# A change to a kernel

A Trainium2 kernel in raw Bass. Each change is traced through the code before it is run; then its result is given, and at the end why.

## The inputs

From the reference program:

~~~python
kernel_name = 'mk_conv_attn_hybrid_d4_conv_nchw128_r4_6cc230'
~~~

The reference program's inputs, by name, type and shape:

~~~text
x: float32 [32, 32, 16, 16]
L0_conv_g: float32 [32]
L0_conv_w_qkv: float32 [384, 32]
L0_conv_mem_kv: float32 [2, 4, 32, 4]
L0_conv_w_out: float32 [32, 128]
L0_conv_b_out: float32 [32]
L1_conv_weight_comp: float32 [32, 169]
L1_conv_kpe: float32 [1, 1, 51, 51]
L2_attn_v_matrix: float32 [4, 8, 1, 32, 32]
L2_attn_q_matrix: float32 [4, 8, 1, 32, 32]
L2_ffn_router_w: float32 [32, 8]
L2_ffn_router_b: float32 [8]
L2_ffn_expert_w: float32 [8, 32, 32]
L2_ffn_expert_b: float32 [8, 32]
L3_attn_Wq: float32 [32, 32]
L3_attn_bq: float32 [32]
L3_attn_Wk: float32 [32, 32]
L3_attn_bk: float32 [32]
L3_attn_Wv: float32 [32, 32]
L3_attn_bv: float32 [32]
L3_attn_Wu: float32 [32, 64]
L3_attn_bu: float32 [64]
L3_attn_pos_w: float32 [1023]
L3_attn_ln_gamma: float32 [64]
L3_attn_ln_beta: float32 [64]
L3_attn_Wf: float32 [64, 32]
L3_attn_bf: float32 [32]
L3_ffn_ffn_w1: float32 [33, 19, 32, 128]
L3_ffn_ffn_b1: float32 [33, 19, 128]
L3_ffn_ffn_w2: float32 [33, 19, 128, 32]
L3_ffn_ffn_b2: float32 [33, 19, 32]
L3_ffn_wq: float32 [33, 19, 32, 32]
L3_ffn_wk: float32 [33, 19, 32, 32]
L3_ffn_wv: float32 [33, 19, 32, 32]
L3_ffn_wo: float32 [33, 19, 32, 32]
L3_ffn_attn_mask: bool [33, 19]
L3_ffn_ffn_mask: bool [33, 19]
~~~

## The kernel

This version passes the check below. Parts that the changes do not touch are left out, as marked.

~~~python
import concourse.bass as bass
import numpy as np
from concourse import mybir
from contextlib import ExitStack
F32 = mybir.dt.float32
BF16 = mybir.dt.bfloat16
I32 = mybir.dt.int32
ALU = mybir.AluOpType
ACT = mybir.ActivationFunctionType
AXX = mybir.AxisListType.X
B, C, H, W = 32, 32, 16, 16
N = H * W
# ... lines 13 to 15 left out
CH = 512
NCH = COLS // CH
# ... lines 18 to 39 left out
                       sq[:, g * N + q * NQ:g * N + (q + 1) * NQ], start=first, stop=final)
    return mm
SPREAD_SETS = ((0, 0, G // 2), (4, G // 2, G))
BANKS_FREE = NCH // 2
GH = G // 2
MEAN_BANK = (0, 1, 4, 5)
VAR_BANK = (6, 7)
def spread_rows(pe, m, spread):
    for bank, g0, g1 in SPREAD_SETS:
        for g in range(g0, g1):
            for q in range(QN):
                mm = pe.matmul(m.ps[:, bank + q, (g - g0) * NQ:(g - g0 + 1) * NQ],
                               m.scatter[32 * q:32 * q + 32, g, :], m.rstd[32 * q:32 * q + 32, 0:NQ],
                               start=True, stop=True)
        mm.then_inc(spread, 1)
def spread_chunk(m, k):
# ... lines 56 to 61 stand in the diff
    t = m.lasting if what is None else what
    for _ in range(n):
        pe.matmul(m.ps[:, bank, :], t[:, 0:128], t[:, 0:CH], start=True, stop=True)
def token_norm(m, sem, name, parts, outs, eps, mean_w, gamma=None, ready=None):
    n = len(parts)
    mean_ready = sem(name + "_mean_ready")
    centred = sem(name + "_centred")
    squared = sem(name + "_squared")
    var_ready = sem(name + "_var_ready")
    std_ready = sem(name + "_std_ready")
    inverted = sem(name + "_inverted")
    spread = sem(name + "_spread")
    scaled = sem(name + "_scaled")
    shifted = sem(name + "_shifted")
    ps = m.ps
    sq = [m.tmpA, m.tmpB]
# ... lines 78 to 119 left out
    def run_act(act):
        act.activation(m.warm[:, :], m.eps[0:1, 0:1], ACT.Sqrt)
        def deviation(half):
            act.wait_ge(var_ready, half + 1)
            act.activation(m.rstd[:, (2 + half) * NQ:(3 + half) * NQ], ps[:, VAR_BANK[half], 0:NQ], ACT.Sqrt, bias=eps,
# ... lines 125 to 139 left out
    norm.pe, norm.dve, norm.act, norm.done = run_pe, run_dve, run_act, scaled
    norm.shifted = shifted
    return norm
def linear_attention(nc, m, sem, d):
# ... lines 144 to 195 left out
    added = sem("la_added")
    W2_BANKS = ((6, 30, 32), (4, 0, 15), (5, 15, 30))
    def rows_of(j):
        return slice(32 * j, 32 * j + 32)
    def tokens(u):
        return slice(u * 128, (u + 1) * 128)
# ... lines 202 to 221 left out
    with nc.Block() as block:
# ... lines 223 to 354 left out
        def _(dve):
            own = sem("la_dve")
            for g in range(G):
                c = slice(g * N, (g + 1) * N)
# ... lines 359 to 361 left out
            for g in range(BY_ACT, G):
                c = slice(g * N, (g + 1) * N)
# ... lines 364 to 380 left out
            for k in range(NCH):
                c = slice(k * CH, (k + 1) * CH)
# ... lines 383 to 404 left out
            def invert_sums(u):
                dve.wait_ge(qexp_done, u + 1)
                dve.tensor_reduce(by_head(q_stat(m.qsum, u)), q_unit(u), AXX, ALU.add).then_inc(qsum_ready, 1)
                dve.wait_ge(qsum_ready, u + 1)
                dve.reciprocal(q_stat(m.qinv, u), q_stat(m.qsum, u)).then_inc(qinv_ready, 1)
            def sum_context(n):
                bank, b0, b1 = W2_BANKS[n]
                dve.wait_ge(w2_ready, n + 1)
                dve.tensor_tensor(m.w2sum[:, b0:b1, :], ps[:, bank, 0:(b1 - b0) * 33].rearrange("p (b c) -> p b c", c=33),
                                  m.kmem[:, b0:b1, :], ALU.add).then_inc(w2_summed, 1)
# ... lines 415 to 448 left out
            for k in range(NCH):
                c = slice(k * CH, (k + 1) * CH)
                dve.wait_ge(out_ready, k + 1)
                dve.scalar_tensor_tensor(m.x[:, c], ps[:, k, :], m.bout[:, 0:1], m.x[:, c],
                                         ALU.add, ALU.add).then_inc(added, 1)
        @block.scalar
        def _(act):
            for g in range(BY_ACT):
                c = slice(g * N, (g + 1) * N)
# ... lines 458 to 463 left out
            def copy_values(u):
                i = u % RND
                act.activation(m.vtok1[u][:, :, :, 0:C],
                               ps[:, 4:8, i * 128:(i + 1) * 128].rearrange("p j (h c) -> p j h c", h=HEADS),
                               ACT.Copy).then_inc(v_copied, 1)
# ... lines 469 to 475 left out
            def copy_queries(u):
                act.wait_ge(qt_ready, u + 1)
                act.activation(qf_unit(u), turned_queries(u), ACT.Copy).then_inc(qt_copied, 1)
# ... lines 479 to 528 left out
        def _(pool):
# ... lines 530 to 558 left out
            for half in range(2):
                g = slice(half * G // 2, (half + 1) * G // 2)
# ... lines 561 to 569 left out
def peripheral_convolution(nc, m, sem, d):
# ... lines 571 to 588 left out
    added = sem("cv_added")
# ... lines 590 to 608 left out
    with nc.Block() as block:
# ... lines 610 to 618 left out
        def _(pe):
# ... lines 620 to 623 left out
            for q in range(NCH):
                pe.wait_ge(norm.done, 2 * (q + 1))
# ... lines 626 to 653 left out
            for ci in range(C // 4):
                if ci == 1:
                    pe.wait_ge(turned_copied, 2)
                for step, half in (("own", 0), ("shared", 0), ("shared", 1), ("own", 1)):
                    for cc in range(4):
# ... lines 659 to 665 left out
                        else:
                            cols = slice(half * HR * W, (half + 1) * HR * W)
# ... lines 668 to 682 left out
        def _(act):
            norm.act(act)
            for q in range(NCH):
                act.wait_ge(yt_ready, q + 1)
                act.activation(zt[:, :].rearrange("p (s g x) -> p g s x", s=S, g=G)[:, 2 * q:2 * q + 2],
                               ps[:, q, :].rearrange("p (g s x) -> p g s x", g=2, s=S),
                               ACT.Copy).then_inc(yt_copied, 1)
            for w in made_by[0]:
                act.wait_ge(t_ready, w + 1)
                act.activation(T[:, order[w][0], :], ps[:, w % 4, :], ACT.Copy).then_inc(t_copied_a, 1)
            def copy_out(ci):
                act.wait_ge(out_ready, ci + 1)
                act.activation(m.co[:, ci, :], ps[:, (4 + ci) % 8, 0:N],
                               ACT.Copy).then_inc(out_copied, 1)
            copy_out(0)
            for ci in range(C // 4):
                if ci < LAST:
                    copy_out(ci + 1)
                act.wait_ge(token_ready, ci + 1)
                if ci < LAST:
                    act.activation(token[:, :, :, 4 * ci:4 * ci + 4],
                                   ps[:, (4 + ci) % 8, N:2 * N].rearrange("p (s cc b) -> p s b cc", s=S, cc=4),
                                   ACT.Copy).then_inc(token_copied_a, 1)
                else:
                    act.activation(token_part(ci, 0), by_image(token_half(ci, 0)), ACT.Copy).then_inc(token_copied_a, 1)
# ... lines 708 to 714 stand in the diff
            norm.dve(dve)
            dve.wait_ge(turned, 1)
            dve.tensor_copy(m.kmat[:, :, :].rearrange("p s n -> p (s n)"), ps[:, 4, :]).then_inc(turned_copied, 1)
            dve.wait_ge(turned_copied, 1)
            for w in made_by[1]:
                t = order[w][0]
                half, y = source(t)
                dve.wait_ge(t_ready, w + 1)
                dve.tensor_tensor(T[:, t, :].rearrange("p (c x) -> p c x", c=C),
                                  ps[:, w % 4, :].rearrange("p (c x) -> p c x", c=C),
                                  m.kmat[:, half, None, y * W:(y + 1) * W].broadcast_to([128, C, W]),
                                  ALU.add).then_inc(t_copied_v, 1)
            dve.wait_ge(turned, 2)
            dve.tensor_copy(m.relt[:, :, :].rearrange("p s n -> p (s n)"), ps[:, 5, :]).then_inc(turned_copied, 1)
            prepare(dve, m, made)
            dve.wait_ge(token_ready, LAST + 1)
            dve.tensor_copy(token_part(LAST, 1), by_image(token_half(LAST, 1))).then_inc(token_copied_v, 1)
            for k in range(NCH):
                c = slice(k * CH, (k + 1) * CH)
                dve.wait_ge(back_ready, k + 1)
                dve.tensor_tensor(m.x[:, c], m.x[:, c], ps[:, 4 + k, :], ALU.add).then_inc(added, 1)
def linear_transformer(nc, m, sem):
# ... lines 737 to 757 left out
    added = sem("lt_added")
    def group(j):
        return slice(32 * j, 32 * j + 32)
# ... lines 761 to 776 left out
    with nc.Block() as block:
        @block.tensor
        def _(pe):
            norm.pe(pe)
            for q in range(NCH):
                pe.wait_ge(norm.done, max(q + 1, BANKS_FREE))
# ... lines 783 to 834 left out
                                mm = pe.matmul(ps[:, 4 + i, q * 32:(q + 1) * 32], four(m.ai, i, q), m.ident32[group(i), :],
                                               start=True, stop=True)
                    elif L == 1:
                        mm = crossed(4, m.ac, m.wc)
                    else:
                        mm = crossed(4, m.ai, m.wi)
                    mm.then_inc(v_ready, 1)
            pe.wait_ge(a_by_c, J * LAYERS)
            crossed(0, m.wc, m.ac).then_inc(w_ready, 1)
            pe.wait_ge(w_kept, J)
            for k in range(NCH):
                for h in range(2):
                    g = 2 * k + h
                    mm = pe.matmul(ps[:, 4 + k, h * N:(h + 1) * N], m.wbd[:, g, :], m.z[:, g * N:(g + 1) * N],
                                   start=True, stop=True)
                mm.then_inc(out_ready, 1)
# ... lines 851 to 857 stand in the diff
            mine = (2, 3)
            def keep(out, at, sem_):
                dve.tensor_copy(out, at).then_inc(sem_, 1)
            norm.dve(dve)
            for hf in range(2):
                dve.wait_ge(g_ready, hf + 1)
                for j in mine:
                    keep(*first_gram(j, hf), g_kept)
            for L in range(LAYERS):
                dve.wait_ge(p_ready, L + 1)
                keep(*low_or_high(0, 1), p_low)
                keep(*low_or_high(1, 1), p_high)
                dve.wait_ge(m_ready, L + 1)
                if L < LAYERS - 1:
                    for j in mine:
                        dve.tensor_scalar(blocks(m.ai, j), a_from(j), 1.0 / (N * ZHEADS), None, ALU.mult)                            .then_inc(a_by_i, 1)
# ... lines 874 to 891 left out
            for k in range(NCH):
                c = slice(k * CH, (k + 1) * CH)
                dve.wait_ge(out_ready, k + 1)
                dve.tensor_tensor(m.x[:, c], m.x[:, c], ps[:, 4 + k, :], ALU.add).then_inc(added, 1)
        @block.scalar
        def _(act):
            mine = (0, 1)
            def keep(out, at, sem_):
                act.activation(out, at, ACT.Copy).then_inc(sem_, 1)
            norm.act(act)
            for q in range(NCH):
                act.wait_ge(zt_ready, q + 1)
                act.activation(zt[:, q * CH:(q + 1) * CH], ps[:, q, :], ACT.Copy).then_inc(zt_copied, 1)
# ... lines 905 to 908 left out
            for L in range(LAYERS):
# ... lines 910 to 913 left out
                if L < LAYERS - 1:
                    for j in mine:
                        act.activation(blocks(m.ai, j), a_from(j), ACT.Copy, scale=1.0 / (N * ZHEADS)).then_inc(a_by_i, 1)
                for j in mine:
                    act.activation(m.ac[group(j), :], ps[group(j), 4 + j, 0:G * 32], ACT.Copy,
# ... lines 919 to 937 left out
def mixture_of_experts(nc, m, sem):
# ... lines 939 to 952 left out
    added = sem("me_added")
# ... lines 954 to 962 left out
    with nc.Block() as block:
        @block.tensor
        def _(pe):
            norm.pe(pe)
            for t in range(G * S):
                if t % 4 == 0:
                    pe.wait_ge(norm.done, BANKS_FREE if t < 8 else NCH)
# ... lines 970 to 980 left out
            def gate(w):
# ... lines 982 to 990 left out
            for w in range(J):
                gate(w)
            keep_busy(pe, m, 6, 6)
            turn_gates(1)
            for q in range(NW // J):
                for w in range(J * (q + 1), min(J * (q + 2), NW)):
                    gate(w)
                k, grp, _ = steps_of[J * q]
                if grp == 0:
                    if k == 1:
                        pe.wait_ge(gt_copied, 2)
                    if k >= 2:
                        pe.wait_ge(added, k - 1)
# ... lines 1004 to 1012 left out
        def _(sp):
            for half in range(2):
                part = slice(half * COLS // 2, (half + 1) * COLS // 2)
                sp.wait_ge(norm.done, NCH // 2 * (half + 1))
# ... lines 1017 to 1020 left out
        def add(dve, k):
            c = slice(k * CH, (k + 1) * CH)
            dve.wait_ge(out_ready, 2 * (k + 1))
            dve.tensor_tensor(m.x[:, c], m.x[:, c], ps[:, 6 + k % 2, :], ALU.add).then_inc(added, 1)
        @block.vector
        def _(dve):
# ... lines 1027 to 1034 left out
            def choose_experts(half):
# ... lines 1036 to 1041 left out
                step(dve.tensor_tensor(l, ps[:, (0, 5)[half], 0:HT * E].rearrange("p (t e) -> p t e", e=E),
                                       m.rb[:, None, :].broadcast_to(bc), ALU.add))
# ... lines 1044 to 1049 left out
                step(dve.scalar_tensor_tensor(k, one, -3.0e38, l, ALU.mult, ALU.add))
# ... lines 1051 to 1055 left out
                step(dve.tensor_tensor(sel, sel, one, ALU.add))
                dve.wait_ge(exp_done, half + 1)
                step(dve.tensor_tensor(sel, sel, lots(m.elg, half), ALU.mult))
                step(dve.tensor_reduce(place, sel, AXX, ALU.add))
                step(dve.reciprocal(share, place))
                tiles = slice(8 * half, 8 * half + 8)
# ... lines 1062 to 1072 left out
            for w in range(NW):
# ... lines 1074 to 1078 left out
                    dve.wait_ge(out_ready, (w - GZ) // J + 1)
                dve.tensor_tensor(m.gz[:, w % GZ, :], m.zrep[:, j, k * CH:(k + 1) * CH], ps[:, w % GATE_BANKS, :],
                                  ALU.mult).then_inc(gated, 1)
                if w % E == E - 1 and k >= 1:
                    add(dve, k - 1)
            add(dve, NCH - 1)
        @block.scalar
        def _(act):
            norm.act(act)
            for half in range(2):
                act.wait_ge(differences, half + 1)
                act.activation(lots(m.elg, half), lots(m.lg, half), ACT.Exp).then_inc(exp_done, 1)
            for half in range(2):
                act.wait_ge(gt_ready, half + 1)
                act.activation(m.gt[:, half * 1024:(half + 1) * 1024], turned_gates(half),
                               ACT.Copy).then_inc(gt_copied, 1)
# ... lines 1095 to 1101 stand in the diff
    z = m.z
    vm = m.vm
    vtok = m.tmpA
    exact = [m.tmpB, m.rstd]
    q, k_ = exact
    projected = sem("sa_projected")
    silu_done = sem("sa_silu_done")
    q_masked = sem("sa_q_masked")
    v_ready = sem("sa_v_ready")
    v_biased = sem("sa_v_biased")
    v_done = sem("sa_v_done")
    v_zeroed = sem("sa_v_zeroed")
    v_spread = sem("sa_v_spread")
    scores_ready = sem("sa_scores_ready")
    causal_done = sem("sa_causal_done")
    below_squared = sem("sa_below_squared")
# ... lines 1118 to 1126 left out
    def rows_of(j):
        return slice(32 * j, 32 * j + 32)
# ... lines 1129 to 1131 left out
    with nc.Block() as block:
        @block.tensor
        def _(pe):
            norm.pe(pe)
            for x in range(2):
                for k in range(NCH):
                    if x == 0:
                        pe.wait_ge(norm.done, max(k + 1, BANKS_FREE))
# ... lines 1140 to 1173 left out
            def values(u0):
                g, h, _ = order[u0]
                if u0 % UG == 0:
                    if g == 0:
                        pe.wait_ge(v_biased, NCH)
                        for s in range(S):
                            position(0, s)
                    pe.wait_ge(v_spread, AH if g < 2 else 2 * AH)
                pe.wait_ge(act_done, u0 // 2 + 1)
                for s in range(S):
                    at = 0 if s == 0 else N
                    for k in range(2):
                        for u in (u0, u0 + 1):
                            j = 2 * order[u][2] + k
                            mm = pe.matmul(ps[rows_of(j), 6 + g % 2, s * 128:N], vm[:, (2 * g + s) * J + j, h, :],
                                           m.att[:, u % SLOTS, k, at:at + N - s * 128],
                                           start=(h == 0 and s == 0), stop=(h == AH - 1 and s == S - 1))
                            if k == 1 and s == S - 1:
                                mm.then_inc(pv_ready, 1)
                if g + 1 < G and u0 % UG >= UG - 2 * S:
                    position(g + 1, u0 % UG // 2 - S)
            for u in range(0, NU + LAG, 2):
# ... lines 1196 to 1200 left out
                if u >= LAG:
                    values(u - LAG)
        @block.vector
        def _(dve):
            norm.dve(dve)
            def mask_queries(k, h):
                if h == 0:
                    dve.wait_ge(silu_done, k + 1)
                c = slice(k * CH, (k + 1) * CH)
# ... lines 1210 to 1217 left out
            for k in range(NCH):
                dve.wait_ge(v_ready, k + 1)
                dve.tensor_tensor(vtok[:, k * CH:(k + 1) * CH].rearrange("p (a d) -> p a d", d=32),
                                  ps[:, NCH + k, :].rearrange("p (a d) -> p a d", d=32),
                                  m.bv[:, None, :].broadcast_to([128, 16, 32]), ALU.add).then_inc(v_biased, 1)
# ... lines 1223 to 1239 left out
        def _(act):
            norm.act(act)
            for x in range(2):
                for k in range(NCH):
                    c = slice(k * CH, (k + 1) * CH)
# ... lines 1245 to 1247 left out
            def silu_values(k):
                c = slice(k * CH, (k + 1) * CH)
# ... lines 1250 to 1257 left out
            def spread_values(first, end):
                act.wait_ge(v_done, end)
                t = slice(4 * J * first, 4 * J * end)
                for h in range(AH):
                    c = slice(AHD * h, AHD * (h + 1))
                    act.activation(vm[:, t, h, c], vtok[:, first * CH:end * CH].rearrange("p (t d) -> p t d", d=32)[:, :, c],
                                   ACT.Copy).then_inc(v_spread, 1)
            silu_values(0)
            act.wait_ge(v_zeroed, 1)
            spread_values(0, 1)
            for u in range(NU):
                act.wait_ge(causal_done, u + 1)
                act.activation(m.att[:, u % SLOTS, :, 128:N], ps[:, 2 * (u % 3):2 * (u % 3) + 2, 128:N],
                               ACT.Square).then_inc(below_squared, 1)
                if u % 2 == 0 and u >= 2:
                    silu(u - 2)
                if 2 <= u <= NCH:
                    silu_values(u - 1)
                if u == NCH + 2:
                    spread_values(1, NCH)
            silu(NU - 2)
# ... lines 1279 to 1285 stand in the diff
                pool.tensor_tensor(diagonal(u), diagonal(u), diagonal(u), ALU.mult).then_inc(diag_squared[1], 1)
    gamma = [(m.gam[:, i:i + 1], m.bet[:, i:i + 1]) for i in range(2)]
    norm = token_norm(m, sem, "sa_norm", [m.sa, m.pa], [m.sa, m.pa], EPS_A, m.blkmean64, gamma)
    u_ready = sem("sa_u_ready")
    gated = sem("sa_gated")
    f_ready = sem("sa_f_ready")
    relu_done = sem("sa_relu_done")
    summed = sem("sa_summed")
    both = ((1, m.pa), (0, m.sa))
    last_norm = token_norm(m, sem, "ln4", [m.x], [m.h], EPS_T, m.blkmean,
                           ready=lambda eng, k: eng.wait_ge(summed, NCH + k + 1))
    def run_pe(pe):
        norm.pe(pe)
        for w, (i, _) in enumerate(both):
            pe.wait_ge(norm.done, 2 * BANKS_FREE if w == 0 else 2 * NCH)
            for k in range(NCH):
# ... lines 1302 to 1310 left out
    def run_dve(dve, first):
        norm.dve(dve)
        for w, (i, part) in enumerate(both):
            for k in range(NCH):
                c = slice(k * CH, (k + 1) * CH)
                dve.wait_ge(norm.shifted, 2 * k + i + 1)
                dve.wait_ge(u_ready, NCH * w + k + 1)
                dve.scalar_tensor_tensor(part[:, c], ps[:, 4 * w + k, :], m.bu[:, i:i + 1], part[:, c],
                                         ALU.add, ALU.mult).then_inc(gated, 1)
        for k in range(NCH):
            c = slice(k * CH, (k + 1) * CH)
            dve.tensor_tensor(m.x[:, c], m.x[:, c], z[:, c], ALU.add).then_inc(summed, 1)
        for k in range(NCH):
            c = slice(k * CH, (k + 1) * CH)
            dve.wait_ge(relu_done, k + 1)
            dve.wait_ge(summed, k + 1)
            dve.tensor_tensor(m.x[:, c], m.x[:, c], m.tmpB[:, c], ALU.add).then_inc(summed, 1)
# ... lines 1328 to 1338 left out
    gate = Mem()
    gate.pe, gate.dve, gate.act, gate.done, gate.f_ready = run_pe, run_dve, run_act, last_norm.done, f_ready
    m.gate = gate
def next_codes(dve, m, made, prod, n=0):
# ... lines 1343 to 1347 left out
    dve.scalar_tensor_tensor(m.nextcode[:, :], m.revop[:, :], float(SPAN), m.nextcode[:, :],
                             ALU.mult, ALU.add).then_inc(made, 1)
    dve.wait_ge(made, n + 3)
    return n + 3
def routed_blocks(nc, m, sem):
# ... lines 1353 to 1355 left out
    def m_ps(g):
        return ps[:, 7 if g == 0 else 2, 0:N // 2].bitcast(BF16)
    def turned_bank(g, j):
        return RING[(J * g + j) % 3]
    gate = m.gate
    ut, vtok = m.tmpA, m.tmpB
    go = {e: sem("rb_go_" + e) for e in ("sp", "pe", "act", "pool", "dve")}
    tables = sem("rb_tables")
    zeroed = sem("rb_zeroed")
    ctl = sem("rb_ctl")
    cleared = sem("rb_cleared")
    added = sem("rb_added")
    NLOAD = 3
    PE_TURNS = 4
    NAMES = ("loaded", "up_loaded", "matrices", "mats_ready", "mats_masked", "u_ready", "u_copied", "vt_ready",
             "vt_copied", "s_ready", "max_done", "parts", "m_ready", "m_copied", "st_ready", "exp_done", "pv_ready",
# ... lines 1372 to 1378 stand in the diff
    for p in range(2):
        sets.append({name: sem(f"rb{p}_{name}") for name in NAMES})
    def rows_of(j):
        return slice(32 * j, 32 * j + 32)
    def pair(h):
        return (2, 3) if h == 0 else (0, 1)
    def scored(g, h):
        return 2 * g + h + 1
    def state(eng, name, regs, p):
        eng.wait_ge(go[name], 1)
        eng.reg_load(regs, m.state[0:1, 4 * p:4 * p + 3])
        eng.sem_clear(go[name])
    def running(eng, regs):
        return eng.snap(regs[0]) < NB
    def in_turns(eng, regs, body, turns=2, first=0):
        def others(i):
            with eng.If(running(eng, regs)):
                body((first + i) % 2)
                if i + 1 < turns:
                    others(i + 1)
        with eng.While(lambda: running(eng, regs)):
            body(first)
            others(1)
    def up_pair(r):
        return slice(2 * (r % 3), 2 * (r % 3) + 2)
# ... lines 1404 to 1412 left out
    with nc.Block() as block:
        @block.sync
        def _(sp):
            regs = registers(sp, "sp")
            sp.dma_start(m.atab[:, :], m.d_atab).then_inc(tables, 16)
            def body(p):
                sg = sets[p]
                at = sp.snap(regs[0], min_val=0, max_val=NB - 1) * NOPS + sp.snap(regs[1], min_val=0, max_val=NOPS - 1)
                at = sp.snap(at, min_val=0, max_val=NB * NOPS - 1)
                def row(t):
                    return t[bass.ds(at, 1)]
                with sp.If(sp.snap(regs[2]) > 1):
                    sp.dma_start(m.wsm[p].rearrange("d k (j c) -> d k j c", j=J),
                                 row(m.d_small)[0].rearrange("d (k c) -> d k c", k=4)[:, :, None, :]
                                 .broadcast_to([C, 4, J, C])).then_inc(sg["matrices"], 16)
                with sp.Else():
                    sp.nop()
                sp.dma_start(m.w1[p], row(m.d_w1).broadcast_to([J, C, HID])).then_inc(sg["up_loaded"], 16)
                sp.dma_start(m.b1[:, p:p + 1], row(m.d_b1)[0]).then_inc(sg["loaded"], 16)
                sp.dma_start(m.w2f[p], row(m.d_w2)[0]).then_inc(sg["loaded"], 16)
                sp.dma_start(m.b2[:, p:p + 1], row(m.d_b2).broadcast_to([J, C, 1])).then_inc(sg["loaded"], 16)
                state(sp, "sp", regs, 1 - p)
            state(sp, "sp", regs, 0)
            sp.wait_ge(gate.f_ready, NCH)
            in_turns(sp, regs, body)
            for k in range(NCH):
                sp.wait_ge(added, k + 1)
# ... lines 1440 to 1443 left out
        def _(pe):
            regs = registers(pe, "pe")
            def parts(p, leading=False):
                sg, old = sets[p], sets[1 - p]
                def scores(g, j, half):
                    cols = slice(g * N, (g + 1) * N)
# ... lines 1450 to 1495 left out
                def values(g):
                    pe.wait_ge(sg["exp_done"], J * (g + 1))
                    if g >= 1:
                        pe.wait_ge(sg["sums_turned"], g)
                    for t in range(S):
                        for j in range(J):
                            at = (2 * g + t) * 128 + 32 * j
                            mm = pe.matmul(ps[rows_of(j), 6, 0:N], vtok[:, at:at + 32],
                                           m.et[:, g % 2, j, t * N:(t + 1) * N], start=(t == 0), stop=(t == S - 1))
                    mm.then_inc(sg["pv_ready"], 1)
# ... lines 1506 to 1518 left out
                def project(k, bank):
                    pe.wait_ge(old["z2_copied"], k + 1)
# ... lines 1521 to 1528 left out
                def matrices(q):
                    pe.wait_ge(sets[q]["matrices"], 16)
# ... lines 1531 to 1533 left out
                    mm.then_inc(sets[q]["mats_ready"], 1)
                def next_matrices():
                    state(pe, "pe", regs, 1 - p)
                    with pe.If(running(pe, regs)):
                        with pe.If(pe.snap(regs[2]) > 1):
                            matrices(1 - p)
                        with pe.Else():
                            pe.nop()
                def attention():
                    if leading:
# ... lines 1544 to 1553 left out
                    pe.sem_inc(old["through"], 1)
# ... lines 1555 to 1563 left out
                    for g in range(G):
# ... lines 1565 to 1569 left out
                        if g >= 1:
                            values(g - 1)
# ... lines 1572 to 1576 left out
                            maxima(g + 1)
                        if g >= 1:
                            sums(g - 1)
                    values(G - 1)
                    sums(G - 1)
                def feed_forward(state_ready=None):
                    alone = state_ready is not None
                    pe.wait_ge(sg["up_loaded"], 16)
                    def up(r):
                        k, half = divmod(r, 2)
                        if r >= 3:
                            wait_relu(pe, sg, r - 3)
                        for i in range(2):
                            j = 2 * half + i
                            mm = pe.matmul(ps[:, 2 * (r % 3) + i, :], m.w1[p][rows_of(j), :],
                                           h[rows_of(j), k * CH:(k + 1) * CH], start=True, stop=True)
# ... lines 1593 to 1599 stand in the diff
                            if k == NCH - 1:
                                pe.wait_ge(sg["y_last"], 1)
                        up(2 * k)
                        up(2 * k + 1)
                    def first_token():
                        pe.wait_ge(sg["loaded"], 16 * NLOAD)
                        pe.wait_ge(sg["first_relu"], 1)
                        pe.matmul(ps[0:1, 7, 64:64 + C], m.ztok[:, 0:1], m.w2f[p], start=True, stop=False)
                        pe.matmul(ps[0:1, 7, 64:64 + C], m.b2[0:C, p:p + 1], m.ident32[0:C, :],
                                  start=False, stop=True).then_inc(sg["first_ready"], 1)
                    def first_hidden():
                        pe.matmul(ps[:, 7, 0:1], m.w1[p][0:C, :], h[0:C, 0:1], start=True, stop=True)\
                            .then_inc(sg["first_up"], 1)
                    if alone:
# ... lines 1614 to 1619 stand in the diff
                        chunk_up(0)
                    first_token()
                    for k in range(NCH):
                        if k + 1 < NCH:
# ... lines 1624 to 1633 stand in the diff
                        if k >= 2:
                            pe.wait_ge(sg["z2_copied"], k - 1)
                        if k == NCH - 1:
                            next_matrices()
                        wait_relu(pe, sg, 2 * k)
                        wait_relu(pe, sg, 2 * k + 1)
                        for j in range(J):
                            mm = pe.matmul(ps[32 * j:32 * j + 32, 7 - k % 2, :], m.w2f[p], m.z1[:, (J * k + j) % 8, :],
                                           start=True, stop=True)
                        mm.then_inc(sg["z2_ready"], 1)
                def last_copied(k):
                    pe.wait_ge(old["z2_copied"], k + 1)
                def normed(k):
                    pe.wait_ge(gate.done, BANKS_FREE if k < BANKS_FREE else NCH)
                def without_feed_forward():
# ... lines 1649 to 1652 left out
                    pe.sem_inc(sg["z2_copied"], NCH)
                    next_matrices()
                def alone():
                    if leading:
                        pe.sem_inc(old["through"], 1)
                    feed_forward(normed if leading else last_copied)
                def with_attention():
                    attention()
                    with pe.If(pe.snap(regs[2]) < 3):
                        feed_forward()
                    with pe.Else():
                        without_feed_forward()
                return alone, with_attention
            def body(p):
                alone, with_attention = parts(p)
                with pe.If(pe.snap(regs[2]) < 2):
                    alone()
                with pe.Else():
                    with_attention()
            gate.pe(pe)
            pe.sem_inc(sets[1]["z2_copied"], NCH)
            state(pe, "pe", regs, 0)
            with pe.If(running(pe, regs)):
                alone, with_attention = parts(0, True)
                with pe.If(pe.snap(regs[2]) < 2):
                    alone()
                    in_turns(pe, regs, body, PE_TURNS, 1)
                with pe.Else():
                    pe.wait_ge(gate.done, NCH)
                    with_attention()
                    in_turns(pe, regs, body, 2, 1)
        @block.scalar
        def _(act):
            regs = registers(act, "act")
            def body(p):
                sg = sets[p]
                def attention():
                    for k, bank in enumerate((4, 5, 7, 6)):
                        act.wait_ge(sg["u_ready"], k + 1)
                        act.activation(ut[:, k * CH:(k + 1) * CH], ps[:, bank, :], ACT.Copy).then_inc(sg["u_copied"], 1)
                    def copy_values(k, bank):
                        act.wait_ge(sg["vt_ready"], k + 1)
                        act.activation(vtok[:, k * CH:(k + 1) * CH], ps[:, bank, :], ACT.Copy).then_inc(sg["vt_copied"], 1)
                    copy_values(0, 4)
                    act.wait_ge(sg["m_ready"], 1)
                    act.activation(m.mrow[:, 0, :], m_ps(0), ACT.Copy).then_inc(sg["m_copied"], 1)
                    copy_values(1, 5)
                    def keep(g):
                        act.wait_ge(sg["pv_ready"], g + 1)
                        act.activation(m.yz[:, g, 0:N], ps[:, 6, 0:N], ACT.Copy).then_inc(sg["y_kept"], 1)
# ... lines 1703 to 1715 left out
                def down(k):
                    act.wait_ge(sg["z2_ready"], k + 1)
                    act.activation(h[:, k * CH:(k + 1) * CH], ps[:, 7 - k % 2, :], ACT.Identity,
                                   bias=m.b2[:, p:p + 1]).then_inc(sg["z2_copied"], 1)
# ... lines 1720 to 1736 left out
                    relu(6)
                    down(2)
                    state(act, "act", regs, 1 - p)
                    down(NCH - 1)
                with act.If(act.snap(regs[2]) > 1):
                    attention()
                with act.Else():
                    act.nop()
                with act.If(act.snap(regs[2]) < 3):
                    feed_forward()
                with act.Else():
                    state(act, "act", regs, 1 - p)
                act.sem_inc(sg["through"], 1)
            gate.act(act)
            act.activation(m.warm[:, :], m.eps[0:1, 0:1], ACT.Exp)
# ... lines 1752 to 1758 stand in the diff
            pool.memset(m.parts[:, :, :, :, :], 0.0).then_inc(zeroed, 1)
            pool.wait_ge(zeroed, 1)
            def body(p):
                sg, old = sets[p], sets[1 - p]
                def split(g):
                    part = [m.parts[:, g % 2, :, :, 3 * g + i] for i in range(3)]
                    upper = [m.upper[:, g % 2, :, :, 3 * g + i, 1] for i in range(2)]
                    pool.wait_ge(sg["max_done"], scored(g, 1))
                    pool.tensor_tensor(part[1], part[0], upper[0], ALU.subtract).then_inc(sg["parts"], 1)
                    pool.wait_ge(sg["parts"], 2 * g + 1)
                    pool.tensor_tensor(part[2], part[1], upper[1], ALU.subtract).then_inc(sg["parts"], 1)
                def normalise(g):
                    pool.wait_ge(sg["inv_done"], g + 1)
                    pool.tensor_tensor(h[:, g * N:(g + 1) * N], m.yz[:, g, 0:N], m.yz[:, g, N:2 * N],
                                       ALU.mult).then_inc(sg["y_made"], 1)
                def add_halves(g, i):
                    pool.wait_ge(sg["exp_done"], J * g + 2 * i + 2)
                    if g >= 2:
                        pool.wait_ge(sg["sums_ready"], g - 1)
                    two = slice(2 * i, 2 * i + 2)
                    pool.tensor_tensor(m.esum[:, g % 2, two, :], m.et[:, g % 2, two, 0:N], m.et[:, g % 2, two, N:2 * N],
                                       ALU.add).then_inc(sg["halves_added"], 1)
                def attention():
                    split(0)
                    split(1)
                    add_halves(0, 0)
                    for g in range(1, G):
                        add_halves(g - 1, 1)
                        if g + 1 < G:
                            split(g + 1)
                            add_halves(g, 0)
                        if g >= 2:
# ... lines 1791 to 1798 stand in the diff
                with pool.Else():
                    pool.nop()
                state(pool, "pool", regs, 1 - p)
            state(pool, "pool", regs, 0)
            in_turns(pool, regs, body)
        @block.vector
        def _(dve):
            regs = registers(dve, "dve")
            def choose(p, again=True, row=None, read=None, state=h):
                n = 0
                def step(ins):
                    nonlocal n
                    ins.then_inc(ctl, 1)
                    n += 1
                    dve.wait_ge(ctl, n)
                r, sc = row, m.csc
# ... lines 1815 to 1819 left out
                if read is not None:
                    dve.sem_inc(read, 1)
                step(dve.tensor_reduce(sc[:, 1:2], m.ckey[:, :], AXX, ALU.max))
                step(dve.tensor_scalar(m.packed[:, :], sc[:, 1:2], -1.0, float((TOP + 1) * SPAN - 1),
                                       ALU.mult, ALU.add))
                if again:
                    dve.wait_ge(cleared, 1)
                    dve.sem_clear(cleared)
# ... lines 1828 to 1833 left out
                for x in go.values():
                    dve.sem_inc(x, 1)
                dve.tensor_scalar(m.lim[:, :], st[:, 0:1], -128.0, float(SPAN - 1 - 128), ALU.mult,
                                  ALU.add).then_inc(ctl, 1)
                dve.wait_ge(ctl, n + 3)
                dve.sem_clear(ctl)
            def candidates():
                next_codes(dve, m, ctl, m.cprod[:, :, :])
                dve.sem_clear(ctl)
            def body(p):
                sg = sets[p]
# ... lines 1845 to 1893 left out
                def feed_forward():
# ... lines 1895 to 1897 left out
                    def relu(r):
# ... lines 1899 to 1901 left out
                        dve.tensor_scalar(hidden_pair(r), ps[:, up_pair(r), :], m.b1[:, p:p + 1], 0.0, ALU.add,
# ... lines 1903 to 1905 left out
                    state(dve, "dve", regs, 1 - p)
                with dve.If(dve.snap(regs[2]) > 1):
                    attention()
                with dve.Else():
                    candidates()
                with dve.If(dve.snap(regs[2]) < 3):
                    feed_forward()
                with dve.Else():
                    dve.wait_ge(sg["y_made"], G - 1)
                    dve.wait_ge(sg["y_last"], 1)
                    choose(1 - p)
                    state(dve, "dve", regs, 1 - p)
                dve.sem_inc(sg["through"], 1)
            def first_choice():
                choose(0, again=False, state=m.x)
# ... lines 1921 to 1932 stand in the diff
    m.ps = ctx.enter_context(nc.psum_tensor("ps", [128, 8, CH], F32))
    R_ = sb("R", [128, 4 * B * N])
    P_ = sb("P", [128, 2 * COLS])
    Q_ = sb("Q", [128, 2 * COLS])
    m.x = sb("x", [128, COLS])
    m.z = sb("z", [128, COLS])
    m.tmpA = sb("tmpA", [128, COLS])
    m.tmpB, m.rstd = Q_[:, 0:COLS], Q_[:, COLS:2 * COLS]
    def view(at, names, dims, dt=F32, base=R_):
        size = 1
        for d in dims:
            size *= d
        t = base[:, at:at + (size // 2 if dt == BF16 else size)]
        if dt != F32:
            t = t.bitcast(dt)
# ... lines 1948 to 2021 left out
    def packed(t, dims_of):
        out, at = [], 0
        for dims in dims_of:
            out.append(view(at, "", dims, base=t))
# ... lines 2026 to 2045 left out
    m.eps = sb("eps", [128, 2])
    m.gs = sb("gs", [128, 1])
    m.small = sb("small", [128, 4])
    m.warm = sb("warm", [1, 1])
# ... lines 2050 to 2094 left out
def load_first(nc, m, sem, d):
# ... lines 2096 to 2103 left out
    with nc.Block() as block:
# ... lines 2105 to 2120 left out
        def _(pool):
            pool.memset(m.tmpA[:, 0:CH], 0.0).then_inc(cleared, 1)
            pool.memset(m.eps[:, 0:1], EPS_GN).then_inc(set_up, 1)
            pool.memset(m.eps[:, 1:2], EPS_A).then_inc(set_up, 1)
# ... lines 2125 to 2127 left out
        def _(act):
            act.wait_ge(set_up, 4)
            act.activation(m.warm[:, :], m.eps[0:1, 0:1], ACT.Sqrt)
            act.wait_ge(moments, G)
            act.activation(m.std8[:, :], m.bag[:, 1:2 * G:2], ACT.Sqrt, bias=m.eps[:, 0:1]).then_inc(std, 1)
# ... lines 2133 to 2147 left out
def second_norm(m, sem, d):
# ... lines 2149 to 2152 left out
    done = sem("gn1_done")
# ... lines 2154 to 2161 left out
    def run_dve(dve):
# ... lines 2163 to 2171 left out
        for g in range(G):
            c = slice(g * N, (g + 1) * N)
            dve.tensor_scalar(m.z[:, c], m.x[:, c], m.bag[:, 2 * g:2 * g + 1], m.inv8[:, g:g + 1],
                              ALU.subtract, ALU.mult).then_inc(done, 1)
    def run_act(act):
        for s, t in enumerate((m.ol, m.orr)):
            act.activation(m.onehot[s][:, :], t[:, :], ACT.Copy).then_inc(cast, 1)
        act.wait_ge(m.loaded_classes, 16 * 16)
        for s in range(2):
            act.activation(m.bparts[s][:, 0, :], rest[s], ACT.Copy).then_inc(cast, 1)
        act.wait_ge(moments, G)
        act.activation(m.std8[:, :], m.bag[:, 1:2 * G:2], ACT.Sqrt, bias=m.eps[:, 0:1]).then_inc(std, 1)
        for s in range(2):
            act.wait_ge(left, s + 1)
            act.activation(m.bparts[s][:, 1, :], rest[s], ACT.Copy).then_inc(cast, 1)
# ... lines 2187 to 2196 left out
    norm.done, norm.cast, norm.left = done, cast, left
    return norm
def prepare(dve, m, made):
# ... lines 2200 to 2222 left out
    step(dve.scalar_tensor_tensor(cd, m.maskf[:, :], 3.0, cd, ALU.mult, ALU.add))
    step(dve.scalar_tensor_tensor(cd, m.maskaf[:, :], -2.0, cd, ALU.mult, ALU.add))
    bc = [1, NB + 1, NOPS]
    base = m.base[:, :, :]
    step(dve.tensor_scalar(m.ro[:, :], m.revop[:, :], 4.0, float(SPAN - 1 - TOP * 4 - TOP * 128), ALU.mult, ALU.add))
    step(dve.tensor_scalar(m.rs[:, :], m.revstep[:, :], 128.0, None, ALU.mult))
    step(dve.tensor_tensor(base, m.rs[:, :].unsqueeze(2).broadcast_to(bc), m.ro[:, None, :].broadcast_to(bc), ALU.add))
# ... lines 2230 to 2232 left out
def conv_attn_hybrid(nc, d):
    m = Mem()
    with ExitStack() as ctx:
# ... lines 2236 to 2243 left out
        m.loaded = ctx.enter_context(nc.semaphore("loaded"))
# ... lines 2245 to 2247 left out
        sems = []
        def held(stack):
            def sem(name):
                sems.append(stack.enter_context(nc.semaphore(name)))
                return sems[-1]
            return sem
        early = ctx.enter_context(ExitStack())
        sem = held(early)
        load_first(nc, m, sem, d)
        linear_attention(nc, m, sem, d)
        m.spent = [list(sems)]
        sems.clear()
        middle = ctx.enter_context(ExitStack())
        sem = held(middle)
        peripheral_convolution(nc, m, sem, d)
        m.spent.append(list(sems))
        sems.clear()
        late = ctx.enter_context(ExitStack())
        sem = held(late)
        linear_transformer(nc, m, sem)
        m.spent.append(list(sems))
        sems.clear()
        experts = ctx.enter_context(ExitStack())
        sem = held(experts)
# ... lines 2272 to 2274 left out
        m.spent.append(list(sems))
        sem = held(ctx)
# ... lines 2277 to 2382 left out
~~~

## The check

Each version is built for the chip and then run in the instruction-level simulator with its race detector on. The run must end, and the outputs must be finite and agree with the reference within bounds. A version can fail by a data race, a semaphore race, a deadlock, NaN or inf, wrong values, a read of memory that it has not written, or a refusal by the build. The simulator fills memory that was never written with NaN and refuses most reads of bytes that still belong to an earlier tile. The race detector takes semaphore waits and drains, with what follows from them, as order. Queue order serves between TensorE's matmuls and transposes, except in the row-tile case below; on another engine it does not order a compute instruction's write after an earlier compute instruction's read, whatever the distance. It also counts as data races, when nothing orders them, two engines on one PSUM bank and 32-partition quadrant, reads included; two matmuls from different row tiles of one tiling mode into one bank and quadrant; and two Pool instructions in which different Q7 cores both read or both write the same 16 partitions, the cores being counted from each operand's start partition. A wait on an engine's compute instruction covers its earlier compute instructions. Most reads of SBUF or PSUM bytes last written under another tensor's name are refused, padding included.

## Change 1, to the kernel above

~~~diff
--- before.py
+++ after.py
@@ -56,6 +56,14 @@
     bank, g0, g1 = SPREAD_SETS[k // BANKS_FREE]
     at = (2 * k - g0) * NQ
     return m.ps[:, bank:bank + QN, at:at + 2 * NQ].rearrange("p q (g n) -> p g q n", g=2)
+def stretches(sems):
+    found = []
+    for n in sorted(s.num for s in sems):
+        if found and found[-1].stop == n:
+            found[-1] = range(found[-1].start, n + 1)
+        else:
+            found.append(range(n, n + 1))
+    return found
 def by_quarter(t):
     return t.rearrange("p (g q n) -> p g q n", g=2, q=QN)
 def keep_busy(pe, m, bank, n, what=None):
@@ -708,7 +716,7 @@
         @block.gpsimd
         def _(pool):
             norm.pool(pool)
-            for spent in m.spent[0]:
+            for spent in stretches(m.spent[0]):
                 pool.sem_clear(spent)
         @block.vector
         def _(dve):
@@ -851,7 +859,7 @@
         @block.gpsimd
         def _(pool):
             pool.memset(m.wbd[:, :, :], 0.0).then_inc(zeroed, 1)
-            for spent in m.spent[1]:
+            for spent in stretches(m.spent[1]):
                 pool.sem_clear(spent)
         @block.vector
         def _(dve):
@@ -1095,7 +1103,7 @@
         @block.gpsimd
         def _(pool):
             pool.memset(m.gparts[:, :, 3, :], 0.0).then_inc(parts_made, 1)
-            for spent in m.spent[2]:
+            for spent in stretches(m.spent[2]):
                 pool.sem_clear(spent)
 def squared_attention(nc, m, sem):
     ps = m.ps
@@ -1279,7 +1287,7 @@
         @block.gpsimd
         def _(pool):
             pool.memset(vm[:, :, :, :], 0.0).then_inc(v_zeroed, 1)
-            for spent in m.spent[3]:
+            for spent in stretches(m.spent[3]):
                 pool.sem_clear(spent)
             for u in range(1, NU, 2):
                 pool.wait_ge(causal_done, u + 1)
@@ -1372,7 +1380,6 @@
              "y_kept", "halves_added", "sums_ready", "sums_turned", "sums_inverted", "inv_done", "y_made", "y_last",
              "z1_ready", "relu_a", "relu_v", "z2_ready",
              "z2_copied", "first_up", "first_relu", "first_ready", "first_read", "through")
-    finished = sem("rb_finished")
     stored = sem("rb_stored")
     RELU_A, RELU_V = (0, 1, 2, 4, 6), (3, 5, 7)
     sets = []
@@ -1593,7 +1600,7 @@
                         mm.then_inc(sg["z1_ready"], 1)
                     def chunk_up(k):
                         if alone:
-                            if k < NCH - 1:
+                            if k == 0:
                                 state_ready(k)
                         else:
                             pe.wait_ge(sg["y_made"], min(2 * k + 2, G - 1))
@@ -1614,6 +1621,9 @@
                         chunk_up(0)
                         state_ready(NCH - 2)
                         first_hidden()
+                        state_ready(NCH - 1)
+                        if not leading:
+                            pe.sem_inc(old["through"], 1)
                     else:
                         pe.wait_ge(sg["y_made"], 1)
                         first_hidden()
@@ -1624,10 +1634,6 @@
                             chunk_up(k + 1)
                         if k == 0:
                             pe.wait_ge(sg["first_read"], 1)
-                        if k == 1 and alone:
-                            state_ready(NCH - 1)
-                            if not leading:
-                                pe.sem_inc(old["through"], 1)
                         if k == 1 and not alone:
                             pe.wait_ge(sg["y_kept"], G)
                             pe.wait_ge(sg["sums_turned"], G)
@@ -1752,7 +1758,6 @@
             act.sem_inc(sets[1]["through"], 1)
             state(act, "act", regs, 0)
             in_turns(act, regs, body)
-            act.activation(m.warm[:, :], m.eps[0:1, 0:1], ACT.Copy).then_inc(finished, 1)
         @block.gpsimd
         def _(pool):
             regs = registers(pool, "pool")
@@ -1791,8 +1796,8 @@
                             normalise(g - 2)
                     normalise(G - 2)
                 pool.wait_ge(old["through"], 3)
-                for name in NAMES:
-                    pool.sem_clear(old[name])
+                for some in stretches(old.values()):
+                    pool.sem_clear(some)
                 pool.sem_inc(cleared, 1)
                 with pool.If(pool.snap(regs[2]) > 1):
                     attention()
@@ -1921,12 +1926,26 @@
             gate.dve(dve, first_choice)
             dve.sem_inc(sets[1]["through"], 1)
             state(dve, "dve", regs, 0)
-            in_turns(dve, regs, body)
-            dve.wait_ge(gate.done, NCH)
-            dve.wait_ge(finished, 1)
-            for k in range(NCH):
-                c = slice(k * CH, (k + 1) * CH)
-                dve.tensor_tensor(m.x[:, c], m.x[:, c], h[:, c], ALU.add).then_inc(added, 1)
+            def finish(state_ready):
+                for k in range(NCH):
+                    c = slice(k * CH, (k + 1) * CH)
+                    state_ready(k)
+                    dve.tensor_tensor(m.x[:, c], m.x[:, c], h[:, c], ALU.add).then_inc(added, 1)
+            def block_or_end(p):
+                with dve.If(running(dve, regs)):
+                    if p:
+                        body(p)
+                        block_or_end(0)
+                    else:
+                        dve.nop()
+                with dve.Else():
+                    finish(lambda k: dve.wait_ge(sets[1 - p]["z2_copied"], k + 1))
+            with dve.If(running(dve, regs)):
+                with dve.While(lambda: running(dve, regs)):
+                    body(0)
+                    block_or_end(1)
+            with dve.Else():
+                finish(lambda k: dve.wait_ge(gate.done, k + 1))
 def place(nc, m, ctx):
     def sb(name, shape, dt=F32):
         return ctx.enter_context(nc.sbuf_tensor(name, shape, dt))
~~~

### Trace

1. The hunks, in order.
 - Adds `stretches(sems)`: sorts `s.num` and merges neighbouring numbers into `range` objects.
 - Four pool blocks clear `stretches(m.spent[i])`, i = 0 to 3, in place of one handle at a time.
 - Removes semaphore `finished` (`rb_finished`).
 - `chunk_up`, alone case: `state_ready(k)` only for k == 0.
 - Alone prologue: adds `state_ready(NCH - 1)` and the PE increment of `old["through"]` after `first_hidden()`. The same pair is removed from the k == 1 trip.
 - Removes ACT's closing activation into `m.warm`.
 - Pool body clears `stretches(old.values())`.
 - DVE tail: `in_turns` plus waits on `gate.done` and `finished` becomes a hand-written loop, whose `finish` waits on `z2_copied` of the last set, or on `gate.done` if no block runs.

2. `stretches`. For nums 10, 11, 12, 20: 10 opens range(10,11). Then stop == 11 gives range(10,12), and stop == 12 gives range(10,13). 20 opens range(20,21). Does a merge ever swallow a live semaphore? A range grows only when the next listed number equals its stop, so every member is in the list. `rb_cleared`, `rb_ctl` and the `go` semaphores are not in `sets`, so they cannot fall inside. The cleared set equals the old one.

3. Is `sem_clear(range)` accepted, and is it complete before what follows? The definition is not printed, and the Trainium skill does not say. The argument is of a deliberate kind (range with exclusive stop). This stays a residual risk and not a finding. In the body the next line is `pool.sem_inc(cleared, 1)`, on the same pool stream as before. The `m.spent` clears concern semaphores of closed earlier phases. `v_zeroed`, `zeroed` and `parts_made` belong to the current phase and are outside those lists.

4. `chunk_up` waits, with NCH = 4 (banks 4 + k and four-chunk lists; COLS is G*N). Following block, `state_ready = last_copied`:
 - Before: `chunk_up(0)` waits 1; prologue waits 3; `chunk_up(1)` waits 2; `chunk_up(2)` waits 3; trip k == 1 waits 4; `chunk_up(3)` waits for nothing.
 - After: waits 1, 3, then 4, before `first_token` and trips 0 to 3.
 Could chunks 1 and 2 read `h` too early? After a block with feed-forward, value 4 of `old["z2_copied"]` covers ACT's `down(0)` to `down(3)`. All four chunks of `h` are written.
 For the leading block, `normed(2)` already waits `gate.done` NCH, so `normed(3)` adds nothing.

5. Does the earlier wait for 4 deadlock? Old `down(3)` in ACT stands after `state(act, "act", regs, 1 - p)`, which needs `go["act"]`. DVE increments every `go` in one loop, `for x in go.values()`. PE reached the new block only through `next_matrices()`, which waited on `go["pe"]` from that same loop. So `go["act"]` has been given as well. `down(3)` also needs `z2_ready` 4, issued at the end of PE's previous trip, already behind it. Nothing that `down(3)` needs comes from `first_token()` of the new block, which is what now stands after the wait. No cycle.

6. Does the earlier `through` let pool clear too soon? Pool waits for 3: PE, ACT and DVE. In the alone path after the increment, outside `next_matrices()`, PE touches `sg` only: its waits are on `loaded`, `first_relu`, `first_read`, `z2_copied` and the relus. The last use of `old` is the wait for 4, apart from the increment itself and `next_matrices()`, which first waits for `go["pe"]`. Are old matmuls complete? The increment is a sequencer operation and, as the Trainium skill page on PSUM warns, not a completion signal. However, after a block with feed-forward the wait for 4 follows ACT's `down(3)`, which waited on the matmul-attached `z2_ready` 4, so old PE work has finished. `w1`, `w2f`, `b1` and `b2` of the old set are then free: `down(3)` is the last reader of `b2`, and the relus are waited for before the down matmuls.
 For a leading block `alone()` itself increments `old["through"]`, and `if not leading` keeps it from happening twice. The total stays 3.

7. PSUM under the moved wait. `first_hidden` writes bank 7 after value 3, hence after `down(2)` read bank 7. `down(3)` reads bank 6. `chunk_up(0)` uses banks 0 to 3 (r = 0, 1), and `chunk_up(1)` uses 4, 5, 0, 1 with `wait_relu` at r = 3. The order of matmuls is unchanged, and no bank gains an earlier writer, because waits were only moved forward or made redundant.

8. The DVE loop. Zero blocks: the outer `Else` runs `finish` once on `gate.done`. One block: While enters, `body(0)`, `block_or_end(1)` finds not running, and finishes on `sets[0]`; While then tests false. Two: `body(0)`, `body(1)`, `block_or_end(0)` finds not running, and finishes on `sets[1]`. Three: `block_or_end(0)` is running, `nop`, back to While, `body(0)`, finish on `sets[0]`. Each path finishes exactly once, and `sets[1 - p]` is always the set of the last body. `added` reaches 4, matching SP's `wait_ge(added, k + 1)`.

9. Can the wait on `z2_copied` meet stale counts, or be cleared under it? `sets[1]["z2_copied"]` starts at NCH from PE's `sem_inc`. Pool's `body(0)` clears it, and DVE's `choose(..., again=True)` waits `cleared` in the same body before issuing `go`. So before `body(1)` runs, the count is 0. In last body p, pool clears `sets[1-p]` only; `sets[p]` was cleared one body earlier and has no later pool body. Only ACT's `down` increments it, or PE's `sem_inc(sg["z2_copied"], NCH)` in the attention-only case. Values k + 1 are therefore unambiguous.

10. Data behind `finish`. With feed-forward, `down(k)` writes `h[:, c]` and increments upon completion; DVE adds chunk k after k + 1. Chunk 3 waits for 4, replacing what `finished` covered.
 Attention only: `h` comes from pool's `normalise` and the `y_last` producer. DVE itself waits `y_made` G - 1 and `y_last` 1 in its own `Else` before `choose`, so the reads are ordered even apart from `z2_copied`. The lines ahead of PE's `sem_inc` there are left out, but this wait does not depend on them.

11. `m.x` is overwritten: are gate-phase readers of `m.x` done? PE passes `gate.done` NCH before the leading block proceeds beyond its prologue. Every later `z2_copied`, or the `y` waits, descends from that. In the zero-block path, `gate.done` k + 1 orders chunk k; `linear_transformer` reads chunk q of a norm's output upon `max(q + 1, BANKS_FREE)`, which matches per-chunk counting. Whether the statistics pass over `m.x` leaves any reader is in left-out lines, and the path needs no block at all.

12. Removed `finished` and `m.warm` write: the printed waiter of `finished` is removed with it, and no printed line reads `m.warm` afterwards. ACT's last reader or writer that matters is `down(3)`, covered in step 10.

13. Weighing. No printed line yields a race, deadlock or wrong value. The riskiest new access is DVE's read of `h` chunk 3 without `finished`, closed by `dve.wait_ge(sets[1 - p]["z2_copied"], k + 1)` against `down(NCH - 1)`. The remaining doubt is how the builder and the race detector treat a clear over a range. The forecast is a pass.

Verdict before the run: it passes the check (chance of passing: 80 in 100).

### Result

The version passed the check. It also gave the right result on a Trainium2 chip.

## Why change 1 passed

A near version deadlocked:

~~~text
DeadlockException: Deadlock detected!
simulate(): machine quiescent with 24 timeline(s) still parked — deadlock:
  Core 0: PE waits for ACT, ACT waits for PE.
  The program has branches, so an instruction said to be still to come may never run.
  Core 0: PE is stuck at I-6766 (Matmult, kernel.py:1598): rb1_z2_copied (Sem194) is 0 and must be >= 2. ACT I-9446 (Activation, kernel.py:1724) adds 1 on each pass of its loop, and ACT is stuck in that loop at I-9287; 6 more instructions would add to it.
  Core 0: ACT is stuck at I-9287 (Activation, kernel.py:1735): rb0_z1_ready (Sem182) is 2 and must be >= 3. PE I-5546 (Matmult, kernel.py:1598) adds 1 on each pass of its loop, and PE is s
~~~

From that version to this one:

~~~diff
--- before.py
+++ after.py
@@ -1601,5 +1601,5 @@
                     def chunk_up(k):
                         if alone:
-                            if k < NCH - 1:
+                            if k == 0:
                                 state_ready(k)
                         else:
~~~

The riskiest move is the early increment of `old["through"]` on PE. It now stands right after `state_ready(NCH - 1)`, ahead of the loop that calls `chunk_up(1)` and later chunks. Once `through` reaches 3, pool clears every semaphore of `old`, `z2_copied` among them. Any later PE wait on `old["z2_copied"]` would then face zero, and the old set's `down` increments are already spent.

`if k == 0:` keeps this right. `chunk_up(0)` still waits for 1 before the clear is possible. Chunks 1 to 3 wait on nothing in `old`, and need not, since PE has already waited for 4, which covers all of `h`.

The near version kept `if k < NCH - 1:`, so `chunk_up(1)` waited for 2 after the clear. Its message shows this: PE is stuck with `rb1_z2_copied` at 0 and needing 2. ACT is stuck on `rb0_z1_ready`, which is 2 and must be 3. The two are the increments of `chunk_up(0)`; the third would come from the `chunk_up(1)` that PE cannot start. That the pool clear produced the 0 is read from the code; the message does not name it.

The deciding rule comes from the code: no wait for a set's old counts may follow the signal that lets another engine clear it, where that clear can run before the wait.

The trace in hindsight. The forecast was right. Step 6 decided it: outside `next_matrices()`, after the increment PE "touches `sg` only", and "The last use of `old` is the wait for 4". Step 4's list, 1, 3, then 4, supports this. The trace did not say that dropping the waits of chunks 1 and 2 is required and not merely harmless; the near version shows it is.

One sentence of step 9 is too wide: it says that `sets[p]` of the last body "was cleared one body earlier". In a run of one block no earlier body exists, and `sets[0]` has not been cleared by pool; its `z2_copied` has simply not been incremented before that block. The conclusion of the step stands.

Step 3 rested on the unprinted `sem_clear` and step 11 partly on left-out lines and on an analogy with another norm's count. The pass settles that the build and simulator accept the range clears, and the chip run gave the right result. It does not show whether the path with no block was run.

To carry over. When a signal that allows another engine to clear a semaphore set is moved earlier, list every wait on that set that now follows it in program order, including those inside helper functions called later. Each that needs the old counts and that the clear can overtake must go or move ahead of the signal, even if its count was already reached.
